# LSTM layer over 512 steps with a residual input added

A Trainium2 kernel in Tile, and a series of changes to it. Each change is traced through the code, then its result is given.

The step loop runs k from 0 to 511: TensorE adds the recurrent products onto gate banks that ScalarE has seeded from `xw[t]`, then ScalarE and VectorE compute the cell, and `put_step` adds the residual (step 511 adds it in `cell_halves`). The input projection of steps 0 to 7 and 496 to 511 comes from plain matmuls in `direct`, with the bias added by `keep_direct`. The steps between come from block products with fewer multiplications, spread over windows v = k + 4, stored to DRAM by `store` without bias. `load_xw` brings each such row back three steps ahead into one of four `upool` slots of tag `xw`, and `add_bias` adds `bias_sb` on GpSimd. The tile framework follows reads and writes of each tile and inserts the semaphore waits; slot counts per tag bound how far the loads run ahead.

## The inputs

The reference program's inputs, by name, type and shape:

~~~text
x: float32 [32, 512, 512]
cond_1024: float32 [32, 512]
L0_cond_Wx: float32 [512, 2048]
L0_cond_Wh: float32 [512, 2048]
L0_cond_b: float32 [2048]
~~~

## The kernel

This version passes the check below.

~~~python
from bisect import insort
from contextlib import ExitStack
from itertools import count as count_from
import concourse.bass as bass
import concourse.tile as tile
from concourse import mybir
from concourse._compat import with_exitstack
F32 = mybir.dt.float32
AF = mybir.ActivationFunctionType
PSUM = bass.MemoryType.PSUM
DRAM = bass.MemoryType.DRAM
P = 128
B = 32
T = 512
NJ = 4
G = 4
IFG = 3 * P
ROW = 8
NROWS = T // ROW
C = 256
MO = 4
A_OPS = [('add', 2, 3), ('add', 1, 8), ('add', 0, 9), ('add', 6, 7), ('sub', 11, 0), ('sub', 6, 4), ('sub', 13, 2), ('sub', 12, 1), ('add', 1, 3), ('add', 13, 16), ('add', 5, 8), ('add', 3, 5), ('add', 4, 18), ('sub', 6, 0), ('sub', 4, 11), ('add', 5, 22), ('add', 19, 21), ('sub', 7, 19)]
A_OF = [0, 8, 0, 1, 9, 10, 11, 1, 12, 14, 15, 17, 16, 5, 13, 18, 2, 19, 20, 4, 21, 22, 23, 24, 25, 7]
B_OF = [[(2, 1), (3, 1)], [(6, 1)], [(3, 1), (0, -1)], [(4, 1), (6, 1)], [(0, 1), (6, 1)], [(0, 1)], [(1, 1), (3, 1)], [(7, 1), (4, -1)], [(5, 1), (7, 1), (1, -1), (3, -1), (4, -1), (6, -1)], [(3, 1), (0, -1)], [(4, 1), (6, 1), (5, -1), (7, -1)], [(0, 1), (7, -1)], [(4, 1), (0, -1)], [(5, 1)], [(3, 1), (7, -1)], [(2, 1), (1, -1), (6, -1)], [(2, 1), (6, -1)], [(1, 1), (6, 1), (2, -1), (5, -1)], [(2, 1), (1, -1)], [(1, 1)], [(0, 1), (2, 1), (5, 1), (7, 1), (1, -1), (3, -1), (4, -1), (6, -1)], [(1, 1), (3, 1), (7, -1)], [(7, 1)], [(1, 1), (4, 1), (6, 1), (2, -1), (5, -1), (7, -1)], [(4, 1), (7, -1)], [(5, 1), (7, 1), (1, -1), (3, -1)]]
C_OPS = [('sub', 4, 1), ('sub', 26, 3), ('sub', 26, 5), ('sub', 2, 28), ('sub', 3, 28), ('sub', 0, 29), ('add', 7, 29), ('sub', 6, 32), ('add', 3, 32), ('add', 33, 8), ('sub', 8, 0), ('sub', 9, 27), ('add', 35, 10), ('add', 7, 11), ('add', 37, 39), ('add', 27, 12), ('add', 39, 12), ('sub', 14, 40), ('add', 13, 15), ('add', 1, 15), ('sub', 16, 44), ('add', 1, 16), ('sub', 46, 17), ('sub', 45, 18), ('add', 13, 19), ('sub', 19, 49), ('sub', 20, 2), ('sub', 52, 42), ('sub', 21, 19), ('add', 6, 54), ('add', 14, 55), ('add', 14, 54), ('add', 53, 22), ('add', 55, 22), ('sub', 23, 17), ('add', 56, 60), ('add', 58, 61), ('add', 24, 61), ('add', 52, 63), ('add', 36, 63), ('sub', 25, 57), ('sub', 25, 65)]
C_OF = [30, 38, 31, 34, 41, 48, 47, 43, 62, 50, 51, 59, 64, 66, 67, 56]
R = len(A_OF)
PER = ROW * MO
HEAD = 6 * ROW
TAIL = 2 * ROW
NSB = (T - HEAD - TAIL) // PER
END = HEAD + NSB * PER
assert END + TAIL == T
LEAD = 28
NODES = 10
FIXED = 160
ROOM = 4300
FIRST_SUMS = 1200
BETWEEN = 1300
HEAD_ROOM = 5000
COPIED = (23, 24, 25)
SLACK = [3, 3, 5, 8]
AHEAD = 5
def rows_by_use():
    found = []
    def visit(v):
        if v < 2 * MO:
            found.append(v // 2)
        else:
            visit(A_OPS[v - 2 * MO][1])
            visit(A_OPS[v - 2 * MO][2])
    for v in A_OF:
        visit(v)
    return list(dict.fromkeys(found))
ROWS_AT = rows_by_use()
UNITS = [(i, j) for i in range(1, HEAD // ROW) for j in range(NJ)]
RESIDENT = (0, 1, 5)
B_AT = [B_OF.index(b) for b in B_OF]
B_OPS = [
    (0, "add", 2, 3),
    -1,
    (2, "sub", 3, 0),
    -3,
    (3, "add", 4, 6),
    -4,
    (4, "add", 0, 6),
    -5,
    (6, "add", 1, 3),
    -7,
    (11, "sub", 0, 7),
    -12,
    (12, "sub", 4, 0),
    -13,
    (16, "sub", 2, 6),
    -17,
    (15, "sub", 24, 1),
    -16,
    (7, "sub", 7, 4),
    -8,
    (18, "sub", 2, 1),
    -19,
    (10, "sub", 6, 15),
    (10, "sub", 18, 5),
    -11,
    (23, "sub", 18, 26),
    -24,
    (24, "sub", 4, 7),
    -25,
    (17, "sub", 31, 32),
    -18,
    (14, "sub", 3, 7),
    -15,
    (21, "add", 22, 1),
    -22,
    (25, "sub", 5, 29),
    -26,
    (8, "sub", 33, 4),
    (8, "sub", 16, 6),
    -9,
    (20, "add", 16, 0),
    (20, "add", 28, 2),
    -21,
]
def check_sums():
    value = {b: {b: 1} for b in range(8)}
    for op in B_OPS:
        if isinstance(op, int):
            continue
        n, how, a, b = op
        total = dict(value[a])
        for block, sign in value[b].items():
            total[block] = total.get(block, 0) + (sign if how == "add" else -sign)
        value[8 + n] = {block: sign for block, sign in total.items() if sign}
    for n, terms in enumerate(B_OF):
        assert len(terms) == 1 or value[8 + B_AT[n]] == dict(terms)
check_sums()
def windows_of(k):
    return [k + 4]
START = windows_of(HEAD - LEAD)[0]
UNIT_AT = [u if u < NJ else NJ + (u - NJ) * (START - NJ - 1) // (len(UNITS) - NJ - 1) for u in range(len(UNITS))]
assert len(set(UNIT_AT)) == len(UNITS) and max(UNIT_AT) < START
def begin(n):
    half, at = divmod(n, R // 2)
    return PER // 2 * half + at + (at >= 5) + (at >= 9)
def streamed(n):
    return len(B_OF[n]) > 1 or B_OF[n][0][0] not in RESIDENT
LAST = START + PER * (NSB - 1) + begin(R - 1)
HALVES = LAST + 3 - 4
class Job:
    pass
@with_exitstack
def kernel_body(
    ctx: ExitStack,
    tc: tile.TileContext,
    x: bass.AP,
    h0: bass.AP,
    wx: bass.AP,
    wh: bass.AP,
    bias: bass.AP,
    out: bass.AP,
):
    nc = tc.nc
    const = ctx.enter_context(tc.tile_pool(name="const", bufs=1))
    xpool = ctx.enter_context(tc.tile_pool(name="xpool", bufs=7))
    spool = ctx.enter_context(tc.tile_pool(name="spool", bufs=4))
    rpool = ctx.enter_context(tc.tile_pool(name="rpool", bufs=1))
    upool = ctx.enter_context(tc.tile_pool(name="upool", bufs=1))
    opool = ctx.enter_context(tc.tile_pool(name="opool", bufs=2))
    work = ctx.enter_context(tc.tile_pool(name="work", bufs=1))
    dram = ctx.enter_context(tc.tile_pool(name="dram", bufs=1, space=DRAM))
    psum = ctx.enter_context(tc.tile_pool(name="psum", bufs=1, space=PSUM))
    gates = [psum.tile([P, G * P], F32, name=f"gates_{i}") for i in range(2)]
    accs = [psum.tile([P, 2, C], F32, name=f"acc_{i}") for i in range(2)]
    p5 = psum.tile([P, 2, C], F32, name="p5")
    pps = [psum.tile([P, 2, C], F32, name=f"pp_{i}") for i in range(3)]
    bias_t = const.tile([P, G * NJ], F32, name="bias_t")
    bias_sb = const.tile([P, G * P], F32, name="bias_sb")
    h_init = const.tile([P, NJ, B], F32, name="h_init")
    wh_sb = const.tile([P, NJ, NJ, 2 * C], F32, name="wh_sb")
    raw_sb = const.tile([P, 8, 4, C], F32, name="raw_sb")
    raw = [raw_sb[:, i] for i in range(8)]
    tt_ = [const.tile([P, 4, C], F32, name=f"t_{i}") for i in range(8)]
    rows, xw, stored = {}, {}, {}
    def load_row(i, a=0, b=ROW):
        if i not in rows:
            rows[i] = xpool.tile([P, ROW, NJ, B], F32, name=f"row_{i}", tag="row")
        nc.sync.dma_start(
            out=rows[i][:, a:b].rearrange("p t q b -> p (t q b)"),
            in_=x[i][:, a * P : b * P],
        )
    xr = {}
    def load_residual(t):
        m = xr[t] = xr[t + 1] = opool.tile([P, 2, NJ, B], F32, name=f"xr_{t}", tag="xr")
        i, a = divmod(t, ROW)
        nc.sync.dma_start(
            out=m.rearrange("p t q b -> p (t q b)"),
            in_=x[i][:, a * P : (a + 2) * P],
        )
    def load_raw(q):
        k, e = divmod(q, 2)
        nc.sync.dma_start(
            out=raw_sb[:, NJ * k : NJ * k + NJ, 2 * e : 2 * e + 2].rearrange("p j n c -> p j (n c)"),
            in_=wx[NJ * k : NJ * k + NJ, :, 2 * e * C : (2 * e + 2) * C].rearrange("j p c -> p j c"),
        )
    nc.scalar.dma_start(out=bias_t, in_=bias)
    c_init = work.tile([P, P], F32, name="c_init", tag="c", bufs=2)
    nc.vector.memset(c_init, 0.0)
    load_row(0, 0, 4)
    for q in range(4):
        load_raw(q)
    load_row(0, 4, 8)
    load_row(1)
    nc.sync.dma_start(out=h_init.rearrange("p q b -> p (q b)"), in_=h0)
    for k in range(NJ):
        nc.sync.dma_start(out=wh_sb[:, k].rearrange("p j c -> p (j c)"), in_=wh[:, k])
    load_residual(0)
    load_row(2)
    def t_sums(i):
        w, t = raw[i], tt_[i]
        return [
            lambda: nc.vector.tensor_sub(t[:, 0::3], w[:, 1::2], w[:, 0:2]),
            lambda: nc.vector.tensor_sub(t[:, 1], w[:, 3], t[:, 0]),
            lambda: nc.vector.tensor_sub(t[:, 2], w[:, 2], t[:, 1]),
        ]
    def raw_factor(i, s):
        return raw[i][:, {1: 0, 2: 2, 3: 3}[s]] if s in (1, 2, 3) else tt_[i][:, {4: 2, 5: 0, 6: 1, 7: 3}[s]]
    PLACE = {1: (0, 0), 5: (0, 1), 6: (0, 2), 4: (1, 0), 7: (1, 1), 2: (1, 2), 3: (1, 3)}
    kept = {
        n: (
            dram.tile([P, 3 * C], F32, name=f"keep_a_{n}"),
            dram.tile([P, 4 * C], F32, name=f"keep_b_{n}"),
        )
        for n in range(R)
        if streamed(n) and B_AT[n] == n
    }
    def keep(n, blocks, differences):
        a, b = (t.rearrange("p (n c) -> p n c", c=C) for t in kept[n])
        for to, part in (
            (a[:, 0:1], blocks[0]),
            (a[:, 1:3], differences[:, 0:2]),
            (b[:, 0:2], differences[:, 2:4]),
            (b[:, 2:4], blocks[1]),
        ):
            nc.sync.dma_start(out=to, in_=part)
    def ring(n, name):
        return (
            rpool.tile([P, 3, C], F32, name=f"wa_{name}", tag="wa", bufs=3),
            rpool.tile([P, 4, C], F32, name=f"wb_{name}", tag="wb", bufs=4),
        )
    def push_factors():
        v = nc.vector
        made, ops, done = {}, [], []
        def outer(n, how, a, b, part):
            if n not in made:
                made[n] = ring(n, f"make_{n}")
            def source(u):
                if part == 2:
                    return tt_[u] if u < 8 else made[u - 8][1]
                if u < 8:
                    return raw[u][:, 0:1] if part == 0 else raw[u][:, 2:4]
                return made[u - 8][0][:, 0:1] if part == 0 else made[u - 8][0][:, 1:3]
            (v.tensor_add if how == "add" else v.tensor_sub)(source(8 + n), source(a), source(b))
        for n in range(R):
            if streamed(n) and len(B_OF[n]) == 1:
                i = B_OF[n][0][0]
                ops.append((0, lambda n=n, i=i: keep(n, (raw[i][:, 0:1], raw[i][:, 2:4]), tt_[i])))
        for op in B_OPS:
            if isinstance(op, int):
                n = -1 - op
                ops.append((0, lambda n=n: keep(n, (made[n][0][:, 0:1], made[n][0][:, 1:3]), made[n][1])))
            else:
                for part, columns in ((0, C), (1, 2 * C), (2, 4 * C)):
                    ops.append((columns, lambda op=op, part=part: outer(*op, part)))
        for i, (columns, fn) in enumerate(ops):
            def go(fn=fn):
                fn()
                done.append(fn)
            push(2 + (START - 6) * i // len(ops), columns, go, lambda _, i=i: len(done) == i)
    def inner_sums(a, s):
        v = nc.vector
        return [s[:, g] for g in range(4)], [
            lambda: v.tensor_add(s[:, 0], a(1, 0), a(1, 1)),
            lambda: v.tensor_sub(s[:, 1], s[:, 0], a(0, 0)),
            lambda: v.tensor_sub(s[:, 2], a(0, 0), a(1, 0)),
            lambda: v.tensor_sub(s[:, 3], a(0, 1), s[:, 1]),
        ]
    def block(src):
        return lambda g, e: src[:, 4 * g : 4 * g + 4, e]
    def raw_block(i, k):
        return rows[i][:, :, 2 * k : 2 * k + 2]
    due, order = [], count_from(0)
    def push(window, columns, fn, ready):
        insort(due, (window, next(order), columns, fn, ready))
    def run_due(v, room):
        i = spent = 0
        while i < len(due):
            window, _, columns, fn, ready = due[i]
            if window > v and (columns + FIXED > room - spent or not ready(v)):
                i += 1
                continue
            assert ready(window)
            due.pop(i)
            fn()
            spent += columns + FIXED
            i = 0
        return spent
    nodes, node_uses = {}, {}
    node_pairs = [const.tile([P, 2, ROW, 2, B], F32, name=f"nodes_{i}") for i in range(NODES // 2)]
    node_free = [pair[:, e] for pair in node_pairs[:3] for e in range(2)]
    def node(sb, v):
        if v < 2 * MO:
            return raw_block(HEAD // ROW + MO * sb + v // 2, v % 2)
        return nodes[sb, v]
    def node_done(sb, v):
        if v < 2 * MO:
            return
        node_uses[sb, v] -= 1
        if node_uses[sb, v] == 0:
            node_free.append(nodes.pop((sb, v)))
    NODE_USES = [A_OF.count(v) for v in range(2 * MO + len(A_OPS))]
    for _, a, b in A_OPS:
        NODE_USES[a] += 1
        NODE_USES[b] += 1
    def push_sums(job, sb, n):
        def want(v):
            if v < 2 * MO or (sb, v) in node_uses:
                return
            how, a, b = A_OPS[v - 2 * MO]
            want(a)
            want(b)
            node_uses[sb, v] = NODE_USES[v]
            def make():
                dst = nodes[sb, v] = node_free.pop(0)
                fn = nc.vector.tensor_add if how == "add" else nc.vector.tensor_sub
                fn(dst, node(sb, a), node(sb, b))
                node_done(sb, a)
                node_done(sb, b)
            push(
                job.w,
                4 * P,
                make,
                lambda _: len(node_free) > 0 and all(u < 2 * MO or (sb, u) in nodes for u in (a, b)),
            )
        want(A_OF[n])
        s = job.sums = [None] * 4
        def push_sum(i, fn):
            def go():
                s[i] = spool.tile([P, 4, B], F32, name=f"s{i}_{sb}_{n}", tag=f"s{i}", bufs=(4, 6, 4, 4)[i])
                fn(nc.vector, block(node(sb, A_OF[n])))
            push(
                job.w + i,
                P,
                go,
                lambda v: v + 1 >= job.w + i
                and (A_OF[n] < 2 * MO or (sb, A_OF[n]) in nodes)
                and (i % 2 == 0 or s[i // 2] is not None),
            )
        push_sum(0, lambda v, a: v.tensor_add(s[0], a(1, 0), a(1, 1)))
        push_sum(1, lambda v, a: v.tensor_sub(s[1], s[0], a(0, 0)))
        push_sum(2, lambda v, a: v.tensor_sub(s[2], a(0, 0), a(1, 0)))
        push_sum(3, lambda v, a: v.tensor_sub(s[3], a(0, 1), s[1]))
    def left(a, s, sums):
        if s in (1, 2, 4):
            return a(*{1: (0, 0), 2: (0, 1), 4: (1, 1)}[s])
        return sums[{5: 0, 6: 1, 7: 2, 3: 3}[s]]
    jobs = {}
    count = 0
    def new_job(w, late5=False):
        nonlocal count
        job = Job()
        job.w, job.w5 = w, w + late5
        job.acc = accs[w % 2][:, w // 2 % 2]
        job.pp = pps[2 * count % 3], pps[(2 * count + 1) % 3]
        count += 1
        jobs[w] = job
        return job
    def product(job, s):
        dst = {
            1: job.acc,
            6: job.acc,
            7: job.acc,
            5: p5[:, 0],
            2: job.pp[0][:, 0],
            3: job.pp[0][:, 1],
            4: job.pp[1][:, 0],
        }[s]
        for m, (a, w) in enumerate(job.factors(s)):
            for t in range(4):
                nc.tensor.matmul(
                    dst[t * B : (t + 1) * B],
                    a[:, t],
                    w,
                    start=s in (1, 5) and m == 0,
                    stop=True,
                    skip_group_check=True,
                )
    def products(v):
        for late, ss in ((4, (4,)), (2, (7,)), (0, (1,)), (1, (6,)), (0, (5,)), (1, (5,)), (3, (2, 3))):
            job = jobs.get(v - late)
            for s in ss if job else ():
                if s != 5 or job.w5 == v:
                    product(job, s)
                if s == 4:
                    job.release()
    def evacuate(v, room):
        taken = run_due(v - 0.5, FIRST_SUMS)
        for half, late in ((1, 5), (0, 4)):
            job = jobs.get(v - late)
            if job:
                taken += job.finish(half)
        job = jobs.get(v - 1)
        if job:
            job.pu = upool.tile([P, 2, C], F32, name=f"pu_{job.w}", tag="pu", bufs=4)
            nc.scalar.copy(job.pu[:, 0], job.acc)
        for job in (jobs.get(v - 1), jobs.get(v - 2)):
            if job and job.w5 == v - 1:
                job.p5 = upool.tile([P, C], F32, name=f"p5_{job.w}", tag="p5", bufs=4)
                nc.scalar.copy(job.p5, p5[:, 0])
        job = jobs.get(v - 2)
        if job:
            nc.vector.tensor_add(job.pu[:, 1], job.acc, job.p5)
            taken += C + FIXED
        job = jobs.get(v - 3)
        if job:
            taken += run_due(v, min(room - taken, BETWEEN))
            nc.scalar.copy(job.pp[0], job.pu)
            nc.scalar.copy(job.pp[1][:, 0], job.acc)
            nc.vector.tensor_add(job.pp[1][:, 1], job.acc, job.p5)
            taken += C + FIXED
        return taken
    spare = [const.tile([P, 2, 2 * C], F32, name="slot")]
    free = []
    unit_free = spare + [pair.rearrange("p m t e b -> p m (t e b)") for pair in node_pairs[3:]]
    others = [t for i in range(8) if i not in RESIDENT for t in (raw[i], tt_[i])]
    def head_done():
        free.extend(t.rearrange("p (h n) c -> p h (n c)", h=2) for t in others)
        free.extend(spare)
        free.extend(spool.tile([P, 2, 2 * C], F32, name=f"slot_h{i}", tag="sums", bufs=2) for i in range(2))
        node_free.extend(pair[:, e] for pair in node_pairs[3:] for e in range(2))
    def store(i, j, f):
        if i not in stored:
            stored[i] = dram.tile([ROW, P, 2 * C], F32, name=f"xw_{i}", tag="xw", bufs=8)
        to = stored[i].rearrange("(g t) p c -> t p g c", g=2)
        for t in range(4):
            nc.sync.dma_start(out=to[t, j * B : (j + 1) * B], in_=f[t * B : (t + 1) * B])
    def finish_unit(job, i, j):
        def finish(half):
            if half == 0:
                job.f = unit_free.pop(0)
            nc.scalar.copy(job.f[:, half], job.pp[half].rearrange("p n c -> p (n c)"))
            if half:
                store(i, j, job.f)
                unit_free.append(job.f)
            return 0
        return finish
    ready = list(range(R))
    for _, a, b in C_OPS:
        ready.append(max(ready[a], ready[b]))
    by_ready = {n: [R + i for i in range(len(C_OPS)) if ready[R + i] == n] for n in range(R)}
    uses = [0] * len(ready)
    copied = set()
    for i, (_, a, b) in enumerate(C_OPS):
        n = ready[R + i]
        uses[a] += 1
        uses[b] += 1
        for v, other in ((a, b), (b, a)):
            if v < R and (v != n or other == v or n in COPIED):
                copied.add(v)
    for v in C_OF:
        uses[v] += 1
        if v < R:
            copied.add(v)
    users = {v: [R + i for i, (_, a, b) in enumerate(C_OPS) if v in (a, b)] for v in range(len(ready))}
    at_half = set()
    for v in range(len(ready) - 1, R - 1, -1):
        n = ready[v]
        if (n in C_OPS[v - R][1:] and n not in COPIED) or any(ready[u] == n and (u in at_half) for u in users[v]):
            at_half.add(v)
    def done_at(n):
        return begin(n) + 4
    limit = {}
    for v in range(len(ready) - 1, R - 1, -1):
        n = ready[v]
        limit[v] = min(
            [limit[u] if u not in at_half else done_at(ready[u]) for u in users[v]]
            + [done_at(n) + 1 + SLACK[at // NJ] for at, u in enumerate(C_OF) if u == v]
        )
        if v not in at_half and limit[v] < done_at(n) + 2:
            at_half.add(v)
    sums, left_uses, moved = {}, {}, set()
    def last_use(sb, v):
        return [u for u in (C_OPS[v - R][1:] if v >= R else ()) if left_uses.get((sb, u)) == 1 and u not in C_OF]
    def slot(sb, v):
        ends = last_use(sb, v)
        if ends:
            sums[sb, v] = sums[sb, ends[0]]
            moved.add((sb, ends[0]))
        else:
            sums[sb, v] = free.pop(0)
        left_uses[sb, v] = uses[v]
    def used(sb, v):
        if (sb, v) in left_uses:
            left_uses[sb, v] -= 1
            if left_uses[sb, v] == 0:
                f = sums.pop((sb, v))
                if (sb, v) not in moved:
                    free.append(f)
    def put_out(sb, v):
        for at, u in enumerate(C_OF):
            if u == v:
                i, j = divmod(at, NJ)
                store(HEAD // ROW + MO * sb + i, j, sums[sb, v])
                used(sb, v)
    def add(v):
        return nc.vector.tensor_add if C_OPS[v - R][0] == "add" else nc.vector.tensor_sub
    def finish_product(job, sb, n):
        def finish(half):
            pp = job.pp[half].rearrange("p n c -> p (n c)")
            if n in copied:
                if half == 0:
                    slot(sb, n)
                nc.scalar.copy(sums[sb, n][:, half], pp)
            def source(v):
                return pp if v == n else sums[sb, v][:, half]
            taken = 0
            for v in by_ready[n]:
                _, a, b = C_OPS[v - R]
                if v in at_half:
                    if half == 0:
                        slot(sb, v)
                    add(v)(sums[sb, v][:, half], source(a), source(b))
                    taken += 4 * P + FIXED
                    if half == 1:
                        for u in (a, b):
                            if u != n or n in copied:
                                used(sb, u)
            if half == 0:
                return taken
            for v in by_ready[n]:
                if v in at_half:
                    put_out(sb, v)
                    continue
                def go(v=v):
                    _, a, b = C_OPS[v - R]
                    slot(sb, v)
                    add(v)(sums[sb, v], sums[sb, a], sums[sb, b])
                    used(sb, a)
                    used(sb, b)
                    put_out(sb, v)
                push(
                    START + PER * sb + limit[v] - 0.5,
                    8 * P,
                    go,
                    lambda at, v=v: all((sb, u) in sums for u in C_OPS[v - R][1:])
                    and (last_use(sb, v) or len(free) > (at < START + PER * sb + limit[v] - 0.5)),
                )
            return taken
        return finish
    def flat(bank):
        return bank if len(bank.shape) == 2 else bank.rearrange("p n c -> p (n c)")
    def direct(t, bank, qs=range(4)):
        i, a = divmod(t, ROW)
        for q in qs:
            k, e = divmod(q, 2)
            for j in range(NJ):
                nc.tensor.matmul(
                    flat(bank)[j * B : (j + 1) * B],
                    rows[i][:, a, q],
                    raw[NJ * k + j][:, 2 * e : 2 * e + 2].rearrange("p n c -> p (n c)"),
                    start=q == 0,
                    stop=True,
                    skip_group_check=True,
                )
    def keep_direct(t, bank, room=None):
        if room is not None:
            xw[t] = room
        elif t < 4:
            xw[t] = upool.tile([P, G * P], F32, name=f"xw_{t}", tag="xw", bufs=4)
        else:
            xw[t] = node_free[t - 4].rearrange("p t e b -> p (t e b)")
        nc.vector.tensor_add(xw[t], flat(bank), bias_sb)
    pieces = [(t, q) for t in range(END, T) for q in range(NJ)]
    whole = []
    tail_banks = [p5, accs[1 - LAST % 2], accs[LAST % 2], *pps]
    def tail_room():
        if not node_free:
            f = free.pop(0)
            node_free.extend(f[:, e].rearrange("p (t e b) -> p t e b", t=ROW, e=2) for e in range(2))
        return node_free.pop(0).rearrange("p t e b -> p (t e b)")
    def tail_products(v):
        if v < LAST + 3:
            return
        for t in whole:
            keep_direct(t, tail_banks[(t - END) % 6], tail_room())
        whole.clear()
        room = 1 if v <= LAST + 3 else 2
        for t, q in pieces[:room]:
            direct(t, tail_banks[(t - END) % 6], (q,))
            if q == NJ - 1:
                whole.append(t)
        del pieces[:room]
    def load_xw(t):
        xw[t] = upool.tile([P, G * P], F32, name=f"xw_{t}", tag="xw", bufs=4)
        i, a = divmod(t, ROW)
        nc.sync.dma_start(out=xw[t], in_=stored[i][a])
    def add_bias(t):
        nc.gpsimd.tensor_add(xw[t], xw[t], bias_sb)
    halves = gates[HALVES % 2], gates[(HALVES + 1) % 2]
    HP = P // 2
    def half(a, m):
        return a.rearrange("p (g u) -> p g u", u=P)[:, :, m * HP : (m + 1) * HP]
    def bank_half(m):
        return halves[m][:, 0 : G * HP].rearrange("p (g u) -> p g u", u=HP)
    def seed_half(t, m):
        if t < T:
            nc.scalar.copy(bank_half(m), half(xw[t], m))
    def seed_first(t):
        if t == HALVES:
            seed_half(t, 0)
        elif t < HALVES:
            nc.scalar.copy(gates[t % 2][:, 0:IFG], xw[t][:, 0:IFG])
    def seed_last(t):
        if t == HALVES:
            seed_half(t, 1)
        elif t < HALVES:
            nc.scalar.copy(gates[(t + 1) % 2][:, IFG:], xw[t][:, IFG:])
    state = {"c": c_init, "ht": h_init}
    ig = work.tile([P, P], F32, name="ig")
    def h_part(t):
        for g, cols in ((gates[t % 2], slice(0, IFG)), (gates[(t + 1) % 2], slice(IFG, G * P))):
            for k in range(NJ):
                for j in range(NJ):
                    nc.tensor.matmul(
                        g[j * B : (j + 1) * B, cols],
                        state["ht"][:, k, :],
                        wh_sb[:, k, j, cols],
                        start=False,
                        stop=True,
                        skip_group_check=True,
                    )
    def h_halves(t):
        for ks in ((0, 1), (2, 3)):
            for m in range(2):
                for k in ks:
                    for j in range(NJ):
                        nc.tensor.matmul(
                            bank_half(m)[j * B : (j + 1) * B],
                            state["ht"][:, k, :],
                            half(wh_sb[:, k, j], m),
                            start=False,
                            stop=True,
                            skip_group_check=True,
                        )
    def x_last():
        state["x"] = work.tile([P, P], F32, name="x_last")
        nc.vector.transpose(state["x"], xr[T - 1][:, 1].rearrange("p q b -> p (q b)"))
    def cell(t):
        n, tt = divmod(t, ROW)
        s = work.tile([P, G, P], F32, name=f"s_{t}", tag="s")
        fc = work.tile([P, P], F32, name=f"fc_{t}", tag="fc")
        c = work.tile([P, P], F32, name=f"c_{t}", tag="c", bufs=2)
        tc_t, h = ig, fc
        ht = work.tile([P, NJ, B], F32, name=f"ht_{t}", tag="ht", bufs=3)
        g = gates[t % 2].rearrange("p (g u) -> p g u", u=P)
        o = gates[(t + 1) % 2].rearrange("p (g u) -> p g u", u=P)[:, 3]
        nc.scalar.activation(s[:, 0:2], g[:, 0:2], AF.Sigmoid)
        nc.scalar.activation(s[:, 2], g[:, 2], AF.Tanh)
        nc.scalar.activation(s[:, 3], o, AF.Sigmoid)
        nc.vector.tensor_mul(fc, s[:, 1], state["c"])
        nc.vector.tensor_mul(ig, s[:, 0], s[:, 2])
        nc.vector.tensor_add(c, fc, ig)
        nc.scalar.activation(tc_t, c, AF.Tanh)
        nc.vector.tensor_mul(h, s[:, 3], tc_t)
        nc.vector.transpose(ht.rearrange("p q b -> p (q b)"), h)
        state["c"], state["ht"] = c, ht
        put_step(t)
    def cell_halves(t):
        n, tt = divmod(t, ROW)
        s = work.tile([P, G, P], F32, name=f"s_{t}", tag="s")
        fc = work.tile([P, P], F32, name=f"fc_{t}", tag="fc")
        c = work.tile([P, P], F32, name=f"c_{t}", tag="c", bufs=2)
        ht = work.tile([P, NJ, B], F32, name=f"ht_{t}", tag="ht", bufs=3) if t < T - 1 else None
        us = [slice(m * HP, (m + 1) * HP) for m in range(2)]
        def gates_of(m):
            g, u = bank_half(m), us[m]
            nc.scalar.activation(s[:, 0:2, u], g[:, 0:2], AF.Sigmoid)
            nc.scalar.activation(s[:, 2, u], g[:, 2], AF.Tanh)
            nc.scalar.activation(s[:, 3, u], g[:, 3], AF.Sigmoid)
        def sums_of(m):
            u = us[m]
            nc.vector.tensor_mul(fc[:, u], s[:, 1, u], state["c"][:, u])
            nc.vector.tensor_mul(ig[:, u], s[:, 0, u], s[:, 2, u])
            nc.vector.tensor_add(c[:, u], fc[:, u], ig[:, u])
        def end_of(m):
            u = us[m]
            nc.vector.tensor_mul(fc[:, u], s[:, 3, u], ig[:, u])
            if t == T - 1:
                nc.vector.tensor_add(ig[:, u], fc[:, u], state["x"][:, u])
            else:
                nc.vector.transpose(ht[:, 2 * m : 2 * m + 2].rearrange("p q b -> p (q b)"), fc[:, u])
        gates_of(0)
        seed_half(t + 1, 0)
        sums_of(0)
        nc.scalar.activation(ig[:, us[0]], c[:, us[0]], AF.Tanh)
        end_of(0)
        gates_of(1)
        seed_half(t + 1, 1)
        sums_of(1)
        nc.scalar.activation(ig[:, us[1]], c[:, us[1]], AF.Tanh)
        end_of(1)
        if t == T - 1:
            nc.sync.dma_start(out=out[n][:, tt * P : (tt + 1) * P], in_=ig)
            return
        state["c"], state["ht"] = c, ht
        put_step(t)
    def put_step(t):
        n, tt = divmod(t, ROW)
        ht = state["ht"]
        if tt % 2 == 0:
            state["oc"] = opool.tile([P, 2, NJ, B], F32, name=f"oc_{t}", tag="oc")
        (nc.gpsimd if t < T - 3 else nc.vector).tensor_add(state["oc"][:, tt % 2], xr[t][:, tt % 2], ht)
        if tt % 2 == 1 or t == T - 2:
            m = tt % 2 + 1
            nc.sync.dma_start(
                out=out[n][:, (tt + 1 - m) * P : (tt + 1) * P],
                in_=state["oc"][:, 0:m].rearrange("p t q b -> p (t q b)"),
            )
    for u, (i, j) in zip(UNIT_AT, UNITS):
        job = new_job(u)
        job.kind = (i, j)
    for sb in range(NSB):
        for n in range(R):
            job = new_job(START + PER * sb + begin(n), n % (R // 2) in (4, 8, 12))
            job.kind = (sb, n)
    head_sums = {}
    def prepare(v):
        job = jobs.get(v)
        ops = []
        if job is None or job.w >= START:
            return ops
        i, j = job.kind
        for k in range(2):
            if (i, k) not in head_sums:
                if (i, 0) not in head_sums:
                    both = spool.tile([P, 2, 4, 4, B], F32, name=f"s_h{i}", tag="sums", bufs=2)
                head_sums[i, k], more = inner_sums(block(raw_block(i, k)), both[:, k])
                ops += more
        job.factors = lambda s: [
            (left(block(raw_block(i, k)), s, head_sums[i, k]), raw_factor(NJ * k + j, s)) for k in range(2)
        ]
        job.finish = finish_unit(job, i, j)
        job.release = lambda: None
        return ops
    later = [w for w in sorted(jobs) if w >= START]
    def announce(v):
        while later and later[0] <= v + AHEAD:
            job = jobs[later.pop(0)]
            describe(job, *job.kind)
    def describe(job, sb, n):
        if not streamed(n):
            right = lambda s: raw_factor(B_OF[n][0][0], s)
        else:
            right = lambda s: job.ring[PLACE[s][0]][:, PLACE[s][1]]
        job.factors = lambda q: [(left(block(node(sb, A_OF[n])), q, job.sums), right(q))]
        job.finish = finish_product(job, sb, n)
        job.release = lambda: node_done(sb, A_OF[n])
        push_sums(job, sb, n)
    again = [i for i in range(8) if i not in RESIDENT][1::2]
    def fetch(v):
        job = jobs.get(v + 2)
        if job and job.w >= START and streamed(job.kind[1]):
            job.ring = [rpool.tile([P, 3, C], F32, name=f"wa_{job.w}", tag="wa", bufs=3), None]
            nc.sync.dma_start(out=job.ring[0].rearrange("p n c -> p (n c)"), in_=kept[B_AT[job.kind[1]]][0])
        job = jobs.get(v)
        if job and job.w >= START and streamed(job.kind[1]):
            job.ring[1] = rpool.tile([P, 4, C], F32, name=f"wb_{job.w}", tag="wb", bufs=4)
            nc.sync.dma_start(out=job.ring[1].rearrange("p n c -> p (n c)"), in_=kept[B_AT[job.kind[1]]][1])
        if v in (LAST - 4, LAST - 2):
            load_row(END // ROW + (v - LAST + 4) // 2)
        for i in [i for i in range(8) if i not in RESIDENT][2 * (v - LAST) - 2 : 2 * (v - LAST)] if v > LAST else ():
            if i in again:
                f = free.pop(0)
                raw[i] = f.rearrange("p h (n c) -> p (h n) c", c=C)
            else:
                raw[i] = rpool.tile([P, 4, C], F32, name=f"raw_again_{i}", tag="wb", bufs=4)
            nc.sync.dma_start(out=raw[i].rearrange("p n c -> p (n c)"), in_=wx[i])
        sb, rest = divmod(v + 8 - START, PER)
        if v + 6 in UNIT_AT[2 * NJ :: NJ]:
            load_row(3 + UNIT_AT[2 * NJ :: NJ].index(v + 6))
        if rest < MO and 0 <= sb < NSB:
            load_row(HEAD // ROW + MO * sb + ROWS_AT[rest])
    with tc.manual_schedule():
        warm = work.tile([P, G, P], F32, name="warm", tag="s")
        nc.scalar.activation(warm[:, 0], c_init, AF.Sigmoid)
        for m in range(3 * NJ):
            nc.tensor.matmul(
                pps[2][m % NJ * B : (m % NJ + 1) * B].rearrange("p n c -> p (n c)"),
                c_init[:, 0:B],
                c_init.unsqueeze(1).to_broadcast([P, 4, P]),
                start=True,
                stop=True,
            )
        nc.vector.transpose(
            bias_sb.rearrange("p (m l) -> p m l", l=B),
            bias_t.unsqueeze(2).to_broadcast([P, G * NJ, B]),
        )
        firsts = [gates[0], gates[1], pps[0], pps[1]]
        for q in range(4):
            for t in range(4):
                direct(t, firsts[t], (q,))
        for i in range(6):
            for op in t_sums(i):
                op()
        for op in prepare(0):
            op()
        products(0)
        for t in range(4):
            keep_direct(t, firsts[t])
        for i in range(6, 8):
            for op in t_sums(i):
                op()
        push_factors()
        for v, t in enumerate(range(4, ROW), 1):
            direct(t, gates[t % 2])
            for op in prepare(v):
                op()
            if v < 4:
                evacuate(v, 0)
            run_due(0, 2400)
            keep_direct(t, gates[t % 2])
            if v < 4:
                products(v)
                fetch(v)
        seed_first(0)
        seed_last(0)
        seed_first(1)
        for k in range(T):
            if k % 2 == 0 and k + 2 < T:
                load_residual(k + 2)
            if 2 * 4 - 3 <= k and k + 3 < END:
                load_xw(k + 3)
            (h_part if k < HALVES else h_halves)(k)
            if 2 * 4 - 2 <= k and k + 2 < END:
                add_bias(k + 2)
            for m, v in enumerate(windows_of(k)):
                if v == START + 4:
                    assert len(due) == 0 or due[0][0] >= START
                    head_done()
                announce(v)
                room = ROOM if v >= START - 4 else HEAD_ROOM
                run_due(v, room - evacuate(v, room))
                products(v)
                tail_products(v)
                fetch(v)
                if k == T - 2:
                    x_last()
                if m == 0:
                    (cell if k < HALVES else cell_halves)(k)
                    seed_first(k + 2)
                    seed_last(k + 1)
                for op in prepare(v + 1):
                    op()
        assert not due
_INS = ["x", "cond_1024", "L0_cond_Wx", "L0_cond_Wh", "L0_cond_b"]
def _laid_out(name, a):
    import numpy as _np
    if name == "x":
        a = a.reshape(B, NROWS, ROW, NJ, NJ, B).transpose(1, 3, 5, 2, 4, 0).reshape(NROWS, P, ROW * P)
    elif name == "cond_1024":
        a = a.reshape(B, NJ, NJ, B).transpose(1, 3, 2, 0).reshape(P, P)
    elif name == "L0_cond_Wx":
        a = a.reshape(NJ, 2, 2, B, G, NJ, P)[:, :, :, :, [0, 1, 3, 2]]
        a = a.transpose(1, 5, 0, 3, 2, 4, 6).reshape(8, P, 4 * C)
    elif name == "L0_cond_Wh":
        a = a.reshape(NJ, NJ, B, G, NJ, P)[:, :, :, [0, 1, 3, 2]]
        a = a.transpose(0, 2, 1, 4, 3, 5).reshape(P, NJ, NJ * 2 * C)
    else:
        a = a.reshape(G, NJ, P)[[0, 1, 3, 2]]
        a = a.transpose(1, 0, 2).reshape(NJ, G * NJ, B).transpose(0, 2, 1).reshape(P, G * NJ)
    return _np.ascontiguousarray(a)
def kernel(**inputs):
    import numpy as _np
    import concourse.bacc as _bacc
    import concourse.tile as _tile
    from concourse import mybir as _mybir
    from concourse.bass_utils import run_bass_kernel_spmd as _run
    nc = _bacc.Bacc("TRN2", target_bir_lowering=False, num_devices=1, dynamic_dma_scratch_size=1024)
    arrays, args = {}, []
    for name in _INS:
        a = _laid_out(name, _np.asarray(inputs[name]))
        arrays[f"in_{name}_dram"] = a
        args.append(nc.dram_tensor(f"in_{name}_dram", a.shape, _mybir.dt.from_np(a.dtype), kind="ExternalInput").ap())
    args.append(nc.dram_tensor("out_0_dram", (NROWS, P, ROW * P), F32, kind="ExternalOutput").ap())
    with _tile.TileContext(nc) as tc:
        kernel_body(tc, *args)
    r = _run(nc, [arrays], core_ids=[0])
    got = r.results[0]["out_0_dram"]
    got = got.reshape(NROWS, NJ, B, ROW, NJ, B).transpose(5, 0, 3, 1, 4, 2).reshape(B, T, NJ * P)
    got = _np.ascontiguousarray(got)
    last = r.results[0]["out_0_dram"][-1, :, (ROW - 1) * P :]
    got[:, -1] = last.reshape(NJ, B, NJ * B).transpose(1, 0, 2).reshape(B, NJ * P)
    return got
~~~

## The check

Each version is built for the chip and then run in the instruction-level simulator with its race detector on. The run must end, and the outputs must be finite and agree with the reference within bounds. A version can fail by a data race (a PSUM bank conflict among them), a semaphore race, a deadlock, NaN or inf, wrong values, a read of memory that it has not written, or a refusal by the build. The simulator fills memory that was never written with NaN and refuses most reads of bytes that still belong to an earlier tile. Tile gives a tile its slot at its first write; tiles of one tag take their slots in the order in which the code first writes them, while other ready work may be reordered; a deadlock over slots is found when the kernel is built.

## Change 1, to the kernel above

~~~diff
--- before.py
+++ after.py
@@ -38,6 +38,7 @@
 FIRST_SUMS = 1200
 BETWEEN = 1300
 HEAD_ROOM = 5000
+HALF_ROOM = 1500
 COPIED = (23, 24, 25)
 SLACK = [3, 3, 5, 8]
 AHEAD = 5
@@ -538,7 +539,7 @@
         return finish
     def flat(bank):
         return bank if len(bank.shape) == 2 else bank.rearrange("p n c -> p (n c)")
-    def direct(t, bank, qs=range(4)):
+    def direct(t, bank, qs=range(4), cols=slice(0, 512)):
         i, a = divmod(t, ROW)
         for q in qs:
             k, e = divmod(q, 2)
@@ -559,8 +560,8 @@
         else:
             xw[t] = node_free[t - 4].rearrange("p t e b -> p (t e b)")
         nc.vector.tensor_add(xw[t], flat(bank), bias_sb)
-    pieces = [(t, q) for t in range(END, T) for q in range(NJ)]
-    whole = []
+    pieces = [(t, q, e) for t in range(END, T) for q in range(NJ) for e in ((slice(0, 512),) if q == 0 else (slice(0, C), slice(C, 512)))]
+    whole, tail_columns = [], [0]
     tail_banks = [p5, accs[1 - LAST % 2], accs[LAST % 2], *pps]
     def tail_room():
         if not node_free:
@@ -573,18 +574,19 @@
         for t in whole:
             keep_direct(t, tail_banks[(t - END) % 6], tail_room())
         whole.clear()
-        room = 1 if v <= LAST + 3 else 2
-        for t, q in pieces[:room]:
-            direct(t, tail_banks[(t - END) % 6], (q,))
-            if q == NJ - 1:
+        columns = 512 * NJ * (v - LAST - 2) * TAIL // (T - 1 - LAST)
+        while pieces and tail_columns[0] < columns:
+            t, q, cols = pieces.pop(0)
+            direct(t, tail_banks[(t - END) % 6], (q,), cols)
+            tail_columns[0] += cols.stop - cols.start
+            if q == NJ - 1 and cols.stop == 512:
                 whole.append(t)
-        del pieces[:room]
+    def fill_bias(t):
+        xw[t] = upool.tile([P, G * P], F32, name=f"xw_{t}", tag="xw", bufs=4)
+        nc.sync.dma_start(out=xw[t], in_=bias_sb)
     def load_xw(t):
-        xw[t] = upool.tile([P, G * P], F32, name=f"xw_{t}", tag="xw", bufs=4)
         i, a = divmod(t, ROW)
-        nc.sync.dma_start(out=xw[t], in_=stored[i][a])
-    def add_bias(t):
-        nc.gpsimd.tensor_add(xw[t], xw[t], bias_sb)
+        nc.gpsimd.dma_start(out=xw[t], in_=stored[i][a], accum_op=mybir.AluOpType.add)
     halves = gates[HALVES % 2], gates[(HALVES + 1) % 2]
     HP = P // 2
     def half(a, m):
@@ -817,17 +819,17 @@
         for k in range(T):
             if k % 2 == 0 and k + 2 < T:
                 load_residual(k + 2)
+            if 2 * 4 - 4 <= k and k + 4 < END:
+                fill_bias(k + 4)
             if 2 * 4 - 3 <= k and k + 3 < END:
                 load_xw(k + 3)
             (h_part if k < HALVES else h_halves)(k)
-            if 2 * 4 - 2 <= k and k + 2 < END:
-                add_bias(k + 2)
             for m, v in enumerate(windows_of(k)):
                 if v == START + 4:
                     assert len(due) == 0 or due[0][0] >= START
                     head_done()
                 announce(v)
-                room = ROOM if v >= START - 4 else HEAD_ROOM
+                room = HEAD_ROOM if v < START - 4 else ROOM if k < HALVES - 1 else HALF_ROOM
                 run_due(v, room - evacuate(v, room))
                 products(v)
                 tail_products(v)
~~~

It replaces `add_bias` with a `fill_bias` copy followed by an accumulating gpsimd DMA in `load_xw`, gives `direct` a `cols` argument, paces the tail pieces by column count, and adds `HALF_ROOM`. Two things are to be checked: whether each `xw[t]` holds the full bias before `load_xw` adds to it, and whether every tail bank column receives each `q` product exactly once across the split `pieces`.

`fill_bias(k + 4)` runs from trip 4 and `load_xw(k + 3)` from trip 5, so row t is copied from `bias_sb` on trip t − 4 and accumulated on trip t − 3, for t = 8 to 495. Both DMAs write the same tile `xw[t]`, and the tile framework makes the second wait for the first's completion. The full bias is in place before the add.

For each t from `END` = 496 to 511, `pieces` holds one entry for q = 0 and two for each of q = 1, 2, 3, with `cols` 0:256 and 256:512. `direct` accepts `cols`, but its matmul still writes `flat(bank)[j * B : (j + 1) * B]` and reads all 512 columns of `raw`. Only `start=q == 0` restarts a sum; the Trainium skill's page "PSUM — Partial Sum Buffer" says that a matmul without that flag adds where the written bit is set. The seven calls leave P0 + 2·(P1 + P2 + P3) in the bank. `keep_direct` adds the bias to that sum, and `seed_half` puts it under the gates of the last 16 steps, so their outputs are wrong.

Verdict: it gives wrong values.

Result: the version gave wrong values.

~~~text
output 0 (32, 512, 512): relative error 2.072e-02 (under 2e-2 is asked for); farthest at (6, 501, 239): -1.3674122095108032 for -0.392206072807312
~~~

## Change 2, to the kernel above

~~~diff
--- before.py
+++ after.py
@@ -579,12 +579,12 @@
             if q == NJ - 1:
                 whole.append(t)
         del pieces[:room]
+    def fill_bias(t):
+        xw[t] = upool.tile([P, G * P], F32, name=f"xw_{t}", tag="xw", bufs=4)
+        nc.sync.dma_start(out=xw[t], in_=bias_sb)
     def load_xw(t):
-        xw[t] = upool.tile([P, G * P], F32, name=f"xw_{t}", tag="xw", bufs=4)
         i, a = divmod(t, ROW)
-        nc.sync.dma_start(out=xw[t], in_=stored[i][a])
-    def add_bias(t):
-        nc.gpsimd.tensor_add(xw[t], xw[t], bias_sb)
+        nc.gpsimd.dma_start(out=xw[t], in_=stored[i][a], accum_op=mybir.AluOpType.add)
     halves = gates[HALVES % 2], gates[(HALVES + 1) % 2]
     HP = P // 2
     def half(a, m):
@@ -817,11 +817,11 @@
         for k in range(T):
             if k % 2 == 0 and k + 2 < T:
                 load_residual(k + 2)
+            if 2 * 4 - 4 <= k and k + 4 < END:
+                fill_bias(k + 4)
             if 2 * 4 - 3 <= k and k + 3 < END:
                 load_xw(k + 3)
             (h_part if k < HALVES else h_halves)(k)
-            if 2 * 4 - 2 <= k and k + 2 < END:
-                add_bias(k + 2)
             for m, v in enumerate(windows_of(k)):
                 if v == START + 4:
                     assert len(due) == 0 or due[0][0] >= START
~~~

It removes `add_bias`, copies `bias_sb` into `xw[t]` with a sync DMA one step earlier, and makes `load_xw` a gpsimd DMA that accumulates the stored row onto it. Two things are to be checked: whether the four `xw` slots suffice with `fill_bias` running at `k + 4`, and whether each accumulating DMA starts only after the bias and the stored row have landed.

Before the loop `keep_direct` fills `xw_0` to `xw_3`, the four slots of tag `xw`. `seed_first(k + 2)` reads `xw[t]` on trip t − 2 and `seed_last(k + 1)` on trip t − 1; beyond `HALVES` = 469 both `seed_half` calls read it on trip t − 1. `fill_bias` claims `xw[t + 4]` on trip t, so the live rows on trip k are k + 1 to k + 4. That is exactly four, and each claim waits on accesses that stand earlier in the code.

The copy of row t is written on trip t − 4 and the accumulating DMA on trip t − 3, through different queues. The Trainium skill's page "DMA: Bandwidth & Descriptors" says that queues order nothing here and that an accumulate must wait for the earlier DMA's semaphore. Both write tile `xw[t]`, so the framework inserts that wait. The stored row precedes too: row 1's last unit, window 3, is stored in window 8 on trip 4, and `load_xw(8)` is on trip 5. The four rows of block `sb` are stored by windows 41, 49, 62, 67 plus 32·`sb`, ahead of loads at 49, 57, 65, 73.

Verdict: it passes the check.

Result: the version passed the check.

## Change 3, on top of change 2

~~~diff
--- before.py
+++ after.py
@@ -555,7 +555,7 @@
         if room is not None:
             xw[t] = room
         elif t < 4:
-            xw[t] = upool.tile([P, G * P], F32, name=f"xw_{t}", tag="xw", bufs=4)
+            xw[t] = upool.tile([P, G * P], F32, name=f"xw_{t}", tag="xw", bufs=6)
         else:
             xw[t] = node_free[t - 4].rearrange("p t e b -> p (t e b)")
         nc.vector.tensor_add(xw[t], flat(bank), bias_sb)
@@ -580,7 +580,7 @@
                 whole.append(t)
         del pieces[:room]
     def fill_bias(t):
-        xw[t] = upool.tile([P, G * P], F32, name=f"xw_{t}", tag="xw", bufs=4)
+        xw[t] = upool.tile([P, G * P], F32, name=f"xw_{t}", tag="xw", bufs=6)
         nc.sync.dma_start(out=xw[t], in_=bias_sb)
     def load_xw(t):
         i, a = divmod(t, ROW)
~~~

It raises `bufs` from 4 to 6 for the `upool` tiles of tag `xw`, in both `keep_direct` and `fill_bias`. Two things are to be checked: whether SBUF still holds every pool with two more `[P, G * P]` F32 slots, and whether each `xw[t]` keeps its slot from `fill_bias` until `seed_first` and `seed_last` have read it.

In bytes per partition, `const` holds 125504: three arrays of 32768 (`wh_sb`, `raw_sb`, the eight `tt_`), five `node_pairs` of 4096, `slot` 4096, `bias_sb` 2048, `h_init` 512 and `bias_t` 64. `xpool` takes 7 × 4096 = 28672, `spool` 18 × 512 + 2 × 4096 = 17408, `rpool` 3 × 3072 + 4 × 4096 = 25600, and `opool` 4 × 1024 = 4096. `upool` grows from 20480 to 4 × 2048 + 4 × 1024 + 6 × 2048 = 24576. These six pools sum to 225856.

The Trainium skill's page "SBUF — State Buffer" gives 224 KiB, 229376 bytes, per partition. That leaves 3520, before the 1024 of `dynamic_dma_scratch_size`. `work`, the last SBUF pool entered, needs `c` 1024, `ig` 512, `s` 2048, `fc` 512, `ht` 1536 and `x_last` 512, which is 6144.

`xw[t]` is last read on trip t − 1, and from row 8 on its slot is claimed again by `fill_bias` for row t + 6 on trip t + 2, so each row keeps its slot. The space decides: pool `work` cannot be placed.

Verdict: the build refuses it.

Result: the version was refused by the build.

~~~text
ValueError: Not enough space for pool "work" with 6 kb per partition, max_allocated=0 in MemoryType.SB. There was 2.28125 kb per partition left
  Pool allocated at kernel.py:149
  line 875, in kernel: kernel_body(tc, *args)
~~~
